# A change to a kernel

A Trainium2 kernel in Tile. Each change is traced through the code before it is run; then its result is given, and at the end why.

## The inputs

From the reference program:

~~~python
kernel_name = 'mk_adj_resnorm_d4_adj_512_a36b6e'
~~~

The reference program's inputs, by name, type and shape:

~~~text
x: float32 [2708, 512]
adj: float32 [2708, 2708]
L1_gnn_W_sa: float32 [512, 512]
L1_gnn_a_sa: float32 [1, 1024]
L1_gnn_W_gcnb: float32 [512, 512]
L1_gnn_b_gcnb: float32 [512]
L1_gnn_Wa: float32 [1, 1024]
L1_gnn_ba: float32 [1]
L1_gnn_Wb: float32 [1, 1024]
L1_gnn_bb: float32 [1]
L2_gnn_weight: float32 [4, 512, 512]
L3_gnn_W: float32 [512, 512]
L3_gnn_b: float32 [512]
~~~

## The kernel

This version passes the check below.

~~~python
from contextlib import ExitStack
import concourse.bass as bass
import concourse.tile as tile
from concourse import mybir
from concourse._compat import with_exitstack
from concourse.masks import make_identity
F32 = mybir.dt.float32
BF = mybir.dt.bfloat16
AF = mybir.ActivationFunctionType
ALU = mybir.AluOpType
P = 128
EPS = 1e-5
NH = 1354
KT = 11
RANGES = [(0, 384), (384, 384), (768, 256), (1024, 330)]
RANGES0 = [(768, 256), (0, 384), (384, 384), (1024, 330)]
PLAIN = dict(P1=0, P7=1, P5=2, P6=3, P2=4, P4=5, P3=6)
FIRST = [("11", "B11", "a"), ("12", "B21", "a"), ("11", "B12", "b"), ("12", "B22", "b"),
         ("21", "B11", "c"), ("22", "B21", "c"), ("21", "B12", "d"), ("22", "B22", "d")]
STAT = dict(P1="B11", P7="T3", P5="T1", P6="T2", P2="B21", P4="T4", P3="B22")
MOV = dict(P1="11", P7="s3", P5="21", P6="11", P2="12", P4="22", P3="12")
RING = 44
NTMP = 12
def wt(k):
    return min(P, NH - k * P) if k < KT else P
@with_exitstack
def gnn_kernel(ctx: ExitStack, tc: tile.TileContext, x, adjT, w_sa, a_sa, w_gcn, b_gcn, wab, bab, w_hop, w_out,
               b_out, out):
    nc = tc.nc
    N, D = x.shape
    NT = 2 * KT
    DC = D // P
    HD = D // 2
    assert N == 2 * NH and D == 512
    const = ctx.enter_context(tc.tile_pool(name="const", bufs=1))
    feat = ctx.enter_context(tc.tile_pool(name="feat", bufs=1))
    pool = ctx.enter_context(tc.tile_pool(name="pool", bufs=1))
    small = ctx.enter_context(tc.tile_pool(name="small", bufs=6))
    psum = ctx.enter_context(tc.tile_pool(name="psum", bufs=1, space=bass.MemoryType.PSUM))
    dram = ctx.enter_context(tc.tile_pool(name="dram", bufs=1, space=bass.MemoryType.DRAM))
    ident = const.tile([P, P], F32, name="ident")
    make_identity(nc, ident)
    ones_bf = const.tile([P, P], BF, name="ones_bf")
    nc.vector.memset(ones_bf, 1.0)
    ones_f = const.tile([P, 1], F32, name="ones_f")
    nc.vector.memset(ones_f, 1.0)
    neg_half = const.tile([P, 1], F32, name="neg_half")
    nc.vector.memset(neg_half, -0.5)
    neg_s = const.tile([P, NT], F32, name="neg_s")
    neg_s01 = const.tile([P, NT], F32, name="neg_s01")
    g_col = const.tile([P, NT], F32, name="g_col")
    nc.vector.memset(g_col, 0.0)
    gate_x = const.tile([P, NT, 2], F32, name="gate_x")
    gate = const.tile([P, NT, 2], F32, name="gate")
    rcol = const.tile([P, NT, 2], F32, name="rcol")
    rdeg = const.tile([P, NT], F32, name="rdeg")
    wab_sb = const.tile([P, 2 * DC, 2], F32, name="wab_sb")
    bab_sb = const.tile([P, 2], F32, name="bab_sb")
    vmat = const.tile([P, DC, 4], F32, name="vmat")
    def feature(nm):
        return [dram.tile([wt(t % KT), D], F32, name=f"{nm}{t}", tag=f"{nm}{t}") for t in range(NT)]
    X1, XB, X2, Y0, Y1, Y2, X3 = (feature(nm) for nm in ("X1_", "XB_", "X2_", "Y0_", "Y1_", "Y2_", "X3_"))
    X0 = [x[h * NH + k * P : h * NH + k * P + wt(k), :] for h in range(2) for k in range(KT)]
    OUT = [out[h * NH + k * P : h * NH + k * P + wt(k), :] for h in range(2) for k in range(KT)]
    X2T, X3T, SROW, DROW = ({(R0, h): dram.tile([c, w], F32, name=f"{nm}{R0}_{h}", tag=f"{nm}{R0}_{h}")
                             for R0, w in RANGES for h in range(2)}
                            for nm, c in (("X2T", D), ("X3T", D), ("SR", 2), ("DR", 1)))
    def bcast(src, n):
        return bass.AP(tensor=src.tensor, offset=src.offset, ap=[[0, P], [1, n]])
    def ring_tile(nm):
        return pool.tile([P, 384], F32, name=nm, tag="ring", bufs=RING)
    def tmp(nm):
        return pool.tile([P, 384], F32, name=nm, tag="tmp", bufs=NTMP)
    def trans(nm):
        return pool.tile([P, 384], F32, name=nm, tag="ring", bufs=RING)
    def nat(nm):
        return pool.tile([P, D], F32, name=nm, tag="nat", bufs=7)
    def mask_tile():
        return pool.tile([P, 384], BF, name="mask", tag="mask", bufs=3)
    def bank(nm, shape=None):
        return psum.tile(shape or [P, D], F32, name=nm, tag="x", bufs=8)
    events = []
    def at(pos, fn):
        events.append((pos, len(events), fn))
    X = {}
    def feat_tile(s, k):
        if k < KT:
            return feat.tile([P, HD], F32, name=f"{s}_{k}", tag=f"{s}_{k}")
        return feat.tile([P, HD], F32, name=f"{s}_{k}", tag=f"e{k}_0")
    EXT = {"T3": (1, 0), "T1": (1, 1), "T2": (2, 0), "B21": (2, 1), "T4": (3, 0), "B22": (3, 1)}
    ext = {}
    def ext_tile(s, k):
        if s == "B11":
            return feat.tile([P, HD], F32, name=f"eB{k}", tag=f"eB{k}")
        i, half = EXT[s]
        if (k, i) not in ext:
            ext[k, i] = feat.tile([P, D], F32, name=f"e{k}_{i}", tag=f"e{k}_{i}")
        return ext[k, i][:, half * HD : (half + 1) * HD]
    def load_w(src, k):
        ts = []
        for c in range(DC):
            t = feat.tile([P, D], F32, name=f"w{k}_{c}", tag=f"e{k}_{c}")
            nc.scalar.dma_start(out=t, in_=src[c * P : (c + 1) * P, :])
            ts.append(t)
        return ts
    def new_x(s, k):
        X[s, k] = feat_tile(s, k) if k < KT else ext_tile(s, k)
        return X[s, k]
    b12 = {}
    def x_sums(k):
        w = wt(k)
        b = b12.pop(k)
        b11, b21, b22 = (X[s, k] for s in ("B11", "B21", "B22"))
        for d, i, j in (("T1", b, b11), ("T2", b22, "T1"), ("T4", b21, "T2"), ("T3", b22, b)):
            j = X[j, k] if isinstance(j, str) else j
            o = b if d == "T3" and ("B12", k) in X else new_x(d, k)
            nc.vector.tensor_tensor(o[:w], i[:w], j[:w], ALU.subtract)
        X.pop(("B12", k), None)
    def b12_tile(k):
        b12[k] = pool.tile([P, HD], F32, name="b12", tag="b12", bufs=3)
        return b12[k]
    def x_source(src, k):
        if k < KT:
            lo, hi = src[k], src[KT + k]
        else:
            e = (k - KT) * P
            lo, hi = src[0][e : e + P, :], src[0][HD + e : HD + e + P, :]
        return lo[:, :HD], lo[:, HD:], hi[:, :HD], hi[:, HD:]
    def x_load(src, k, s, eng):
        w = wt(k)
        q = x_source(src, k)[("B11", "B12", "B21", "B22").index(s)]
        t = b12_tile(k) if s == "B12" else new_x(s, k)
        eng.dma_start(out=t[:w], in_=q)
    def next_x(base, src, direct, sums=0.95, halves=0.50):
        for k in range(KT):
            late = (k * P) >= RANGES[-1][0]
            q = nc.gpsimd
            f = k / KT
            if not late:
                at(base - 5.8 + f, lambda k=k: x_load(src, k, "B11", q))
                at(base - 1.8 + f, lambda k=k: x_load(src, k, "B21", q))
                at(base - 0.8 + f, lambda k=k: x_load(src, k, "B22", q))
                at(base - 0.8 + f, lambda k=k: x_load(src, k, "B12", q))
                at(base - 0.4 + f, lambda k=k: x_sums(k))
            else:
                at(base + halves + 0.05 * (k - 8), lambda k=k: x_load(src, k, "B21", q))
                at(base + halves + 0.01 + 0.05 * (k - 8), lambda k=k: x_load(src, k, "B22", q))
                if not direct:
                    at(base + 0.3 + 0.1 * (k - 8), lambda k=k: x_load(src, k, "B11", q))
                    at(base + 0.31 + 0.1 * (k - 8), lambda k=k: x_load(src, k, "B12", q))
                at(base + sums + 0.03 * (k - 8), lambda k=k: x_sums(k))
    def next_ext(base, src):
        for k in (KT, KT + 1):
            def go(k=k):
                ext.clear() if k == KT else None
                for s in ("B11",):
                    x_load([src], k, s, nc.scalar)
            at(base + 0.2, go)
            def rest(k=k):
                for s in ("B22", "B12", "B21"):
                    x_load([src], k, s, nc.scalar)
                x_sums(k)
            at(base + 1.05 + 0.2 * (k - KT), rest)
    def sweep(base, nk, ranges, prep=None, extra=None, done=None, evac=None, ext_src=None, lead=0.0, first=False,
              late=None, sums=False):
        A, spare = {}, {}
        for r, (R0, n) in enumerate(ranges):
            plain = first and r == 0
            pb = base + 7 * r - plain
            ph = PLAIN
            ks = range(nk)
            def load(ij, k, R0=R0, n=n, r=r, plain=plain):
                hi, hj = int(ij[0]) - 1, int(ij[1]) - 1
                w = wt(k)
                if plain and ij == "22" and k >= KT - 8:
                    i = k - (KT - 8)
                    if i % 2 == 0:
                        spare[i // 2] = feat.tile([P, D], F32, name="aw", tag=f"e{KT + 1}_{i // 2}")
                    t = spare[i // 2][:, i % 2 * HD : i % 2 * HD + n]
                else:
                    t = ring_tile("a" + ij)
                if k < KT:
                    j0 = hj * NH + k * P
                    src = adjT[j0 : j0 + w, hi * NH + R0 : hi * NH + R0 + n]
                else:
                    e = hj * HD + (k - KT) * P
                    src = ext_src[R0, hi][e : e + P, :]
                nc.sync.dma_start(out=t[:w, :n], in_=src)
                A[r, ij, k] = t
            def prepare(ij, k, r=r, R0=R0, n=n):
                prep(r, R0, n, int(ij[0]) - 1, int(ij[1]) - 1, k, A[r, ij, k])
            def comb(dst, a, b, op, k, n=n, r=r, R0=R0):
                w = wt(k)
                if dst == "s3":
                    A[r, "s3", k] = ring_tile("s3")
                nc.vector.tensor_tensor(A[r, dst, k][:w, :n], A[r, a, k][:w, :n], A[r, b, k][:w, :n], op)
                if sums and (dst, a) in (("21", "21"), ("12", "12")):
                    add_run(R0, int(dst == "21"), n, w, A[r, dst, k])
            when = {"11": (-1.0, 1.0), "21": (-0.4, 1.0), "22": (0.5, 1.0), "12": (2.4, 1.0)}
            cw = {"s3": 0.3, "s1": 1.1, "s2": 2.1, "s4": 5.05}
            pw = {ij: (p + 0.3, f) for ij, (p, f) in when.items()}
            if plain:
                when = {"11": (-4.0, 0.2), "12": (-3.8, 0.2), "21": (-2.4, 0.4), "22": (-1.6, 0.4)}
                pw = {"11": (-0.9, 0.6), "12": (-0.3, 0.6), "21": (1.5, 1.5), "22": (3.0, 1.5)}
            for ij in ("11", "21", "22", "12"):
                for k in ks:
                    p, f = when[ij]
                    at(pb + p - lead + f * k / nk, lambda ij=ij, k=k, load=load: load(ij, k))
                    if prep is not None and k < KT:
                        p, f = pw[ij]
                        at(pb + p + f * k / nk, lambda ij=ij, k=k, prepare=prepare: prepare(ij, k))
            for k in ks if not plain else ():
                f = 0.75 * k / nk
                at(pb + cw["s3"] + f, lambda k=k, comb=comb: comb("s3", "11", "21", ALU.subtract, k))
                at(pb + cw["s1"] + f, lambda k=k, comb=comb: comb("21", "21", "22", ALU.add, k))
                at(pb + cw["s2"] + f, lambda k=k, comb=comb: comb("11", "21", "11", ALU.subtract, k))
                at(pb + cw["s4"] + f, lambda k=k, comb=comb: comb("12", "12", "11", ALU.subtract, k))
            B = {}
            def step(p, k, k0, k1, B=B, n=n, r=r):
                home, start = {"P1": ("u", 1), "P6": ("u", 0), "P7": ("c", 1), "P4": ("c", 0), "P5": ("d", 1),
                               "P3": ("d", 0), "P2": ("a", 1)}[p]
                w = wt(k)
                for c in range(2):
                    if k == k0 and start:
                        B[home, c] = bank("acc" + home)
                    nc.tensor.matmul(B[home, c][:, :n], X[STAT[p], k][:w, c * P : (c + 1) * P],
                                     A[r, MOV[p], k][:w, :n], start=bool(start and k == k0), stop=k == k1,
                                     skip_group_check=True)
            def plain_step(i, k, B=B, n=n, r=r):
                ij, st, home = FIRST[i]
                w = wt(k)
                for c in range(2):
                    if k == 0 and i % 2 == 0:
                        B[home, c] = bank("acc" + home)
                    nc.tensor.matmul(B[home, c][:, :n], X[st, k][:w, c * P : (c + 1) * P], A[r, ij, k][:w, :n],
                                     start=i % 2 == 0 and k == 0, stop=i % 2 == 1 and k == nk - 1)
            if plain:
                for i in range(8):
                    for k in ks:
                        at(pb + i + k / nk, lambda i=i, k=k, step=plain_step: step(i, k))
            for p, i in ph.items() if not plain else ():
                order = list(ks)
                pos = {k: i + k / nk for k in ks}
                if p == "P1" and r == 0 and late is not None:
                    order = [k for k in ks if not 8 <= k < KT] + [8, 9, 10]
                    pos.update({k: i + j / nk for j, k in enumerate(order)})
                    pos.update({k: i + late + 0.05 * (k - 8) for k in (8, 9, 10)})
                for k in ks:
                    at(pb + pos[k], lambda p=p, k=k, step=step, o=order: step(p, k, o[0], o[-1]))
            T = {}
            C = {}
            def copy_out(nm, home, T=T, B=B, n=n):
                for c in range(2):
                    T[nm, c] = tmp(nm)
                    nc.scalar.copy(T[nm, c][:, :n], B[home, c][:, :n])
            def add(nm, t, other, h, e, T=T, B=B, C=C, n=n):
                for c in range(2):
                    o = B[other, c] if len(other) == 1 else T[other, c]
                    d = T[t, c] if nm == t else tmp(nm)
                    nc.vector.tensor_tensor(d[:, :n], T[t, c][:, :n], o[:, :n], ALU.add)
                    T[nm, c] = d
                    if h is not None:
                        C[h, 2 * e + c] = d
            e = 1.02
            if plain:
                def whole(home, h, e, C=C, B=B, n=n):
                    for c in range(2):
                        C[h, 2 * e + c] = tmp("C")
                        nc.scalar.copy(C[h, 2 * e + c][:, :n], B[home, c][:, :n])
                for i, (home, h, e) in enumerate((("a", 0, 0), ("b", 0, 1), ("c", 1, 0), ("d", 1, 1))):
                    at(pb + 2 * i + 2.02, lambda a=(home, h, e), f=whole: f(*a))
            else:
                at(pb + ph["P1"] + e + (late or 0 if r == 0 else 0), lambda f=copy_out: f("P1c", "u"))
                at(pb + ph["P7"] + e, lambda f=copy_out: f("W", "c"))
                at(pb + ph["P5"] + e, lambda f=add: f("W", "W", "d", None, None))
                at(pb + ph["P6"] + e, lambda f=copy_out: f("U2", "u"))
                at(pb + ph["P6"] + e + 0.02, lambda f=add: f("W", "W", "U2", 1, 1))
                at(pb + ph["P2"] + e, lambda f=add: f("P1c", "P1c", "a", 0, 0))
                at(pb + ph["P4"] + e, lambda f=add: f("C21", "U2", "c", 1, 0))
                at(pb + ph["P3"] + e, lambda f=add: f("U2", "U2", "d", 0, 1))
            if extra is not None:
                extra(pb, r, R0, n, A)
            for h in (1, 0):
                ts = list(range(R0 // P, (R0 + n + P - 1) // P))
                last = r == len(ranges) - 1
                p0 = pb + (6.08 if h else 7.06) if not plain else pb + (8.08 if h else 4.08)
                done(p0, 0.12 if last and not h else 0.3, last, R0, n, h, C,
                     [(h * KT + k, k * P - R0, wt(k)) for k in ts])
    def layernorm(dsts, y, w, on_scalar=False):
        st = small.tile([P, 6], F32, name="st")
        nc.vector.bn_stats(st[:w], y[:w])
        mv = small.tile([P, 2], F32, name="mv")
        nc.vector.bn_aggr(mv[:w], st[:w])
        rstd = small.tile([P, 2], F32, name="rstd")
        nc.vector.tensor_scalar(rstd[:w, 0:1], mv[:w, 1:2], EPS, None, ALU.add)
        nc.gpsimd.tensor_tensor(rstd[:w, 1:2], rstd[:w, 0:1], neg_half[:w], ALU.pow)
        if on_scalar:
            nc.vector.scalar_tensor_tensor(rstd[:w, 0:1], mv[:w, 0:1], -1.0, rstd[:w, 1:2], ALU.mult, ALU.mult)
        for d, c0, c1 in dsts:
            if on_scalar:
                nc.scalar.activation(d[:w], y[:w, c0:c1], AF.Identity, bias=rstd[:w, 0:1], scale=rstd[:w, 1:2])
                continue
            nc.vector.tensor_scalar(d[:w], y[:w, c0:c1], mv[:w, 0:1], rstd[:w, 1:2], ALU.subtract, ALU.mult)
    def targets(t, direct, nm):
        if direct:
            k = t % KT
            return [(new_x("B11", k), 0, HD), (b12_tile(k), HD, D)]
        o = nat(nm)
        return [(o, 0, D)]
    def store(dst, dsts, w):
        for d, c0, c1 in dsts:
            nc.gpsimd.dma_start(out=dst[:, c0:c1], in_=d[:w])
    def cols(dsts, c):
        for d, c0, c1 in dsts:
            if c0 <= c * P < c1:
                return d[:, c * P - c0 : (c + 1) * P - c0]
    def untranspose(C, h, lo, w):
        ps = bank("ps_n")
        for c in range(DC):
            nc.tensor.transpose(ps[:w, c * P : (c + 1) * P], C[h, c][:, lo : lo + w], ident)
        return ps
    def transposed(dsts, w):
        ps = bank("ps_t", [P, DC, P])
        for c in range(DC):
            nc.tensor.transpose(ps[:, c, :w], cols(dsts, c)[:w], ident[:w, :w])
        t = pool.tile([P, DC, P], F32, name="xT", tag="xT", bufs=2)
        nc.scalar.copy(t[:, :, :w], ps[:, :, :w])
        return t
    def dense(lhs, wts, w):
        ps = bank("ps_d")
        for c in range(DC):
            nc.tensor.matmul(ps[:w], lhs(c), wts[c], start=c == 0, stop=c == DC - 1)
        return ps
    def fetch(src, nm="ld"):
        t = nat(nm)
        nc.sync.dma_start(out=t[: src.shape[0]], in_=src)
        return t
    def store_T(dst, xT, lo, w):
        nc.gpsimd.dma_start(out=dst[:, lo : lo + w].rearrange("(c p) i -> p c i", p=P), in_=xT[:, :, :w])
    S = [28.0 * s for s in range(8)]
    row, run, rd = {}, {}, {}
    cnt = {}
    def tiles_of(R0, n):
        return list(range(R0 // P, (R0 + n + P - 1) // P))
    def count_tile(R0, n, h, i, t=None, on_vector=False):
        w = wt(i % KT)
        if t is None:
            t = trans("cl")
            j0 = (i // KT) * NH + (i % KT) * P
            nc.sync.dma_start(out=t[:w, :n], in_=adjT[j0 : j0 + w, h * NH + R0 : h * NH + R0 + n])
        m = mask_tile()
        if on_vector:
            nc.vector.tensor_scalar(m[:w, :n], t[:w, :n], 0.0, None, ALU.is_gt)
        else:
            nc.scalar.activation(m[:w, :n], t[:w, :n], AF.Sign)
            nc.scalar.activation(m[:w, :n], m[:w, :n], AF.Relu)
        if i == 0:
            cnt[h] = bank("cnt", [P, 4])
        for j, q in enumerate(tiles_of(R0, n)):
            wq = wt(q)
            nc.tensor.matmul(cnt[h][:wq, j : j + 1], m[:w, q * P - R0 : q * P - R0 + wq], ones_bf[:w, 0:1],
                             start=i == 0 and j == 0, stop=i == NT - 1, skip_group_check=True)
    def count_row(R0, n, h):
        ts = tiles_of(R0, n)
        r = small.tile([P, 2, 4], F32, name="r", bufs=2)
        ps = cnt.pop(h)
        pr = bank("pr")
        if wt(ts[-1]) < P:
            nc.vector.memset(r[:, 0, :], 1.0)
        for j, q in enumerate(ts):
            nc.vector.tensor_scalar(r[: wt(q), 0, j : j + 1], ps[: wt(q), j : j + 1], 1.0, None, ALU.max)
        m = len(ts)
        nc.gpsimd.tensor_tensor(r[:, 1, :m], r[:, 0, :m], neg_half.to_broadcast([P, m]), ALU.pow)
        for j, q in enumerate(ts):
            w = wt(q)
            nc.tensor.transpose(pr[:, q * P - R0 : q * P - R0 + w], r[:w, 1, j : j + 1].to_broadcast([w, P]),
                                ident[:w, :w])
        row[R0, h] = ring_tile("row")
        nc.scalar.copy(row[R0, h][:, :n], pr[:, :n])
    def add_run(R0, h, n, w, t):
        if (R0, h) not in run:
            run[R0, h] = ring_tile("run")
            nc.vector.tensor_copy(run[R0, h][:, :n], t[:, :n])
        else:
            nc.vector.tensor_tensor(run[R0, h][:w, :n], run[R0, h][:w, :n], t[:w, :n], ALU.add)
    def prep0(r, R0, n, h, hj, k, a):
        w = wt(k)
        t = trans("s")
        nc.vector.scalar_tensor_tensor(t[:w, :n], a[:w, :n], 0.0, row[R0, h][:w, :n], ALU.is_gt, ALU.mult)
        nc.vector.tensor_tensor(a[:w, :n], a[:w, :n], t[:w, :n], ALU.add)
        if r == 0:
            add_run(R0, h, n, w, a)
    def run_sums(R0, n, h, after, quarters=True):
        ps = bank("rs", [P, 4])
        t = run[R0, h] if h and quarters else run.pop((R0, h))
        if quarters and h == 0:
            o = run.pop((R0, 1))
            nc.vector.tensor_tensor(t[:, :n], t[:, :n], o[:, :n], ALU.add)
        ts = list(range(R0 // P, (R0 + n + P - 1) // P))
        for i, k in enumerate(ts):
            nc.tensor.matmul(ps[: wt(k), i : i + 1], t[:, k * P - R0 : k * P - R0 + wt(k)], ones_f, start=True,
                             stop=True)
        r = small.tile([P, 4], F32, name="rd", bufs=4)
        for i, k in enumerate(ts):
            after(r[: wt(k), i : i + 1], ps[: wt(k), i : i + 1], h * KT + k, wt(k))
            rd[h * KT + k] = r[:, i : i + 1]
    def extra0(pb, r, R0, n, A):
        if r == 0:
            for h in range(2):
                for i in range(NT):
                    q = f"{h + 1}{i // KT + 1}"
                    at(pb + (-3.7 + 0.05 * i if h == 0 else 0.2 + 0.05 * i),
                       lambda h=h, i=i, q=q: count_tile(R0, n, h, i, A[0, q, i % KT], h == 0))
                at(pb + (-2.0 if h == 0 else 1.4), lambda h=h: count_row(R0, n, h))
        if r + 1 < len(RANGES0):
            R1, n1 = RANGES0[r + 1]
            for h, p in ((0, 1.0), (1, 3.8)):
                for i in range(NT):
                    at(pb + p + 2.5 * i / NT, lambda i=i, h=h: count_tile(R1, n1, h, i))
                at(pb + p + 2.55, lambda h=h: count_row(R1, n1, h))
        def inverse(o, s, t, w):
            nc.vector.reciprocal(o, s)
        at(pb + (6.0 if r else 2.5), lambda: run_sums(R0, n, 0, inverse, r > 0))
        at(pb + (2.6 if r else 4.9), lambda: run_sums(R0, n, 1, inverse, r > 0))
    def done0(p0, dp, last, R0, n, h, C, tiles):
        for i, (t, lo, w) in enumerate(tiles):
            got = {}
            def a(t=t, got=got):
                got["x"] = fetch(X0[t])
            def b(t=t, lo=lo, w=w, got=got):
                ps = untranspose(C, h, lo, w)
                y = got["x"]
                nc.vector.scalar_tensor_tensor(y[:w], ps[:w], rd[t][:w], y[:w], ALU.mult, ALU.add)
                o = targets(t, last and not h, "o")
                layernorm(o, y, w, not last)
                store(X1[t], o, w)
                got["o"] = o
            def c(w=w, got=got):
                got["xT"] = transposed(got["o"], w)
            def d(t=t, lo=lo, w=w, got=got):
                ps = bank("pg", [P, 4])
                for c in range(DC):
                    nc.tensor.matmul(ps[:w], got["xT"][:, c, :w], vmat[:, c, :], start=c == 0, stop=c == DC - 1)
                q = slice(t, t + 1)
                nc.vector.tensor_scalar(neg_s[:w, q], ps[:w, 1:2], -1.0, None, ALU.mult)
                nc.vector.tensor_scalar(neg_s01[:w, q], ps[:w, 1:2], -0.01, None, ALU.mult)
                nc.vector.tensor_tensor(gate_x[:w, t, :], ps[:w, 2:4], bab_sb[:w], ALU.add)
                s = small.tile([P, 2], F32, name="s")
                nc.vector.tensor_copy(s[:w, 0:1], ps[:w, 0:1])
                nc.vector.tensor_scalar(s[:w, 1:2], ps[:w, 0:1], 0.01, None, ALU.mult)
                nc.vector.tensor_tensor(g_col[:w, q], s[:w, 0:1], s[:w, 1:2], ALU.max)
                nc.vector.tensor_tensor(rcol[:w, t, :], g_col[:w, q].to_broadcast([w, 2]), s[:w], ALU.subtract)
                for m in range(2):
                    nc.gpsimd.dma_start(out=SROW[R0, h][m : m + 1, lo : lo + w].rearrange("a i -> i a"),
                                        in_=rcol[:w, t, m : m + 1])
            p = p0 + dp * i
            at(p - 0.3, a)
            at(p, b)
            at(p + 0.5, c)
            at(p + 0.65, d)
    def start0():
        ws = load_w(w_sa, KT)
        nc.scalar.dma_start(out=wab_sb, in_=wab)
        nc.scalar.dma_start(out=bab_sb, in_=bcast(bab, 2))
        y = nat("vy")
        for n in range(2):
            v = nat("va")
            nc.scalar.dma_start(out=v, in_=bcast(a_sa[:, n * D : (n + 1) * D], D))
            for c in range(DC):
                nc.vector.scalar_tensor_tensor(y, ws[c], 1.0, v, ALU.mult, ALU.mult,
                                               accum_out=vmat[:, c, n : n + 1])
        for c in range(DC):
            nc.vector.tensor_copy(vmat[:, c, 2:4], wab_sb[:, DC + c, :])
    def x0_load(k, s):
        if s == "B12":
            X["B12", k] = b12[k] = X["T3", k] = feat_tile("T3", k)
            nc.sync.dma_start(out=b12[k][: wt(k)], in_=x_source(X0, k)[1])
        else:
            x_load(X0, k, s, nc.scalar if s == "B11" else nc.sync)
    for k in range(KT):
        f = k / KT
        at(-5.0 + f, lambda k=k: x0_load(k, "B11"))
        at(-4.5 + 0.3 * f, lambda k=k: x0_load(k, "B21"))
        at(-4.0 + 0.3 * f, lambda k=k: x0_load(k, "B12"))
        at(-3.0 + 0.3 * f, lambda k=k: x0_load(k, "B22"))
        at(6.0 + 0.9 * f, lambda k=k: x_sums(k))
    at(2.6, start0)
    sweep(S[0], KT, RANGES0, prep=prep0, extra=extra0, done=done0, first=True, lead=0.3, sums=True)
    next_x(S[1], X1, True)
    W = {}
    vec = {}
    def start1():
        W[1] = load_w(w_gcn, KT)
        vec[1] = const.tile([P, D], F32, name="vec", tag="vec")
        nc.scalar.dma_start(out=vec[1], in_=bcast(b_gcn, D))
    at(S[1] - 1.0, start1)
    deg = {}
    def extra1(pb, r, R0, n, A):
        ts = list(range(R0 // P, (R0 + n + P - 1) // P))
        def go(ij, k):
            h = int(ij[0]) - 1
            w = wt(k)
            m = mask_tile()
            nc.vector.tensor_scalar(m[:w, :n], A[r, ij, k][:w, :n], 0.0, None, ALU.not_equal)
            first = ij == "11" and k == 0
            if first:
                deg[r] = bank("deg", [P, 8])
            for i, q in enumerate(ts):
                wq = wt(q)
                nc.tensor.matmul(deg[r][:wq, 4 * h + i : 4 * h + i + 1], m[:w, q * P - R0 : q * P - R0 + wq],
                                 ones_bf[:w, 0:1], start=first and i == 0, stop=True, skip_group_check=True)
        for ij, p in (("11", -0.6), ("21", 0.05), ("22", 0.9), ("12", 4.1)):
            for k in range(KT):
                at(pb + p + 0.8 * k / KT, lambda ij=ij, k=k: go(ij, k))
        def end():
            for h in range(2):
                for i, q in enumerate(ts):
                    wq = wt(q)
                    o = rdeg[:wq, h * KT + q : h * KT + q + 1]
                    nc.vector.tensor_scalar(o, deg[r][:wq, 4 * h + i : 4 * h + i + 1], 1.0, None, ALU.max)
                    nc.vector.reciprocal(o, o)
                    nc.gpsimd.dma_start(out=DROW[R0, h][0:1, q * P - R0 : q * P - R0 + wq].rearrange("a i -> i a"),
                                        in_=o)
        at(pb + 5.0, end)
    def done1(p0, dp, last, R0, n, h, C, tiles):
        for i, (t, lo, w) in enumerate(tiles):
            def b(t=t, lo=lo, w=w):
                pz = bank("pz", [P, 2])
                for c in range(DC):
                    nc.tensor.matmul(pz[:w], C[h, c][:, lo : lo + w], wab_sb[:, c, :], start=c == 0,
                                     stop=c == DC - 1)
                nc.vector.tensor_tensor(gate[:w, t, :], pz[:w], gate_x[:w, t, :], ALU.add)
                nc.scalar.activation(gate[:w, t, :], gate[:w, t, :], AF.Sigmoid)
                px = dense(lambda c: C[h, c][:, lo : lo + w], W[1], w)
                y = nat("y")
                nc.vector.tensor_tensor(y[:w], px[:w], vec[1][:w], ALU.add)
                nc.scalar.mul(y[:w], y[:w], gate[:w, t, 1:2])
                nc.gpsimd.dma_start(out=XB[t], in_=y[:w])
            at(p0 + dp * i, b)
    sweep(S[1], KT, RANGES, extra=extra1, done=done1, late=0.85)
    eps_col = const.tile([P, NT], F32, name="eps_col")
    def start2():
        W[2] = load_w(w_sa, KT + 1)
        nc.scalar.activation(eps_col, g_col, AF.Exp)
        nc.vector.tensor_scalar(eps_col, eps_col, 1e-5, None, ALU.mult)
    at(S[2] - 1.9, start2)
    def start2b():
        W[3] = load_w(w_hop[3], KT)
    at(S[2] + 2.5, start2b)
    def prep2(r, R0, n, h, hj, k, a):
        w = wt(k)
        t = hj * KT + k
        e, f = trans("e"), trans("f")
        nc.scalar.activation(e[:w, :n], row[R0, h][0][:w, :n], AF.Exp, bias=neg_s[:w, t : t + 1])
        nc.scalar.activation(f[:w, :n], row[R0, h][1][:w, :n], AF.Exp, bias=neg_s01[:w, t : t + 1])
        nc.vector.tensor_tensor(e[:w, :n], e[:w, :n], f[:w, :n], ALU.min)
        nc.vector.scalar_tensor_tensor(a[:w, :n], a[:w, :n], 0.0, e[:w, :n], ALU.not_equal, ALU.mult)
    def extra2(pb, r, R0, n, A):
        def rows(h):
            row[R0, h] = [ring_tile("row") for _ in range(2)]
            for m in range(2):
                nc.sync.dma_start(out=row[R0, h][m][:, :n], in_=bcast(SROW[R0, h][m : m + 1, :], n))
        def share(o, s, t, w):
            nc.vector.tensor_tensor(o, s, eps_col[:w, t : t + 1], ALU.add)
            nc.vector.reciprocal(o, o)
            nc.vector.tensor_tensor(o, o, gate[:w, t, 0:1], ALU.mult)
        at(pb - 1.6, lambda: rows(0))
        at(pb - 1.0, lambda: rows(1))
        at(pb + 6.0, lambda: run_sums(R0, n, 0, share))
        at(pb + 2.6, lambda: run_sums(R0, n, 1, share))
    def done2(p0, dp, last, R0, n, h, C, tiles):
        gots = []
        for i, (t, lo, w) in enumerate(tiles):
            got = {}
            gots.append(got)
            def a(t=t, got=got):
                got["xb"] = fetch(XB[t])
            def b(t=t, lo=lo, w=w, got=got):
                px = dense(lambda c: C[h, c][:, lo : lo + w], W[2], w)
                y = got["xb"]
                nc.vector.scalar_tensor_tensor(y[:w], px[:w], rd[t][:w], y[:w], ALU.mult, ALU.add)
            def c(t=t, w=w, got=got):
                nc.scalar.activation(got["xb"][:w], got["xb"][:w], AF.Sigmoid)
            def d(t=t, w=w, got=got):
                got["x1"] = fetch(X1[t])
                y = got["x1"]
                nc.vector.tensor_tensor(y[:w], y[:w], got["xb"][:w], ALU.add)
                layernorm([(y, 0, D)], y, w)
                nc.gpsimd.dma_start(out=X2[t], in_=y[:w])
            def e(lo=lo, w=w, got=got):
                xT = transposed([(got["x1"], 0, D)], w)
                store_T(X2T[R0, h], xT, lo, w)
                got["xT"] = xT
            def f(t=t, w=w, got=got):
                ps = dense(lambda c: got["xT"][:, c, :w], W[3], w)
                o = targets(t, last and not h, "y0")
                for tl, c0, c1 in o:
                    nc.scalar.copy(tl[:w], ps[:w, c0:c1])
                store(Y0[t], o, w)
            m = len(tiles)
            g = min(dp, 0.28)
            p = p0 + g * i
            q = p0 + g * m + 0.02 + 0.04 * i
            at(p - 0.3, a)
            at(p, b)
            at(q, c)
            at(q + 0.1, d)
            at(q + 0.32 + 0.6 * dp * i, e)
            at(q + 0.5 + 0.6 * dp * i, f)
    sweep(S[2], KT, RANGES, prep=prep2, extra=extra2, done=done2, lead=0.3, sums=True)
    def hop_done(dst):
        def done(p0, dp, last, R0, n, h, C, tiles):
            for i, (t, lo, w) in enumerate(tiles):
                def b(t=t, lo=lo, w=w):
                    ps = untranspose(C, h, lo, w)
                    o = targets(t, last and not h, "y")
                    for tl, c0, c1 in o:
                        nc.scalar.copy(tl[:w], ps[:w, c0:c1])
                    store(dst[t], o, w)
                at(p0 + dp * i, b)
        return done
    def done5(p0, dp, last, R0, n, h, C, tiles):
        for i, (t, lo, w) in enumerate(tiles):
            got = {}
            def a(t=t, got=got):
                got["x"] = fetch(X2[t])
            def b(t=t, lo=lo, w=w, got=got):
                ps = untranspose(C, h, lo, w)
                y = got["x"]
                nc.vector.tensor_tensor(y[:w], ps[:w], y[:w], ALU.add)
                o = targets(t, last and not h, "o")
                layernorm(o, y, w)
                store(X3[t], o, w)
                got["o"] = o
            def c(lo=lo, w=w, got=got):
                store_T(X3T[R0, h], transposed(got["o"], w), lo, w)
            p = p0 + dp * i
            at(p - 0.3, a)
            at(p, b)
            at(p + 0.5, c)
    for s, hop, src, done in ((3, 2, Y0, hop_done(Y1)), (4, 1, Y1, hop_done(Y2)), (5, 0, Y2, done5)):
        next_x(S[s], src, True, *((1.3, 0.95) if s == 3 else (0.95, 0.5)))
        next_ext(S[s], w_hop[hop])
        sweep(S[s], KT + 2, RANGES, done=done, ext_src=X2T, late=1.4 if s == 3 else 0.85)
    next_x(S[6], X3, True)
    def start6():
        W[6] = load_w(w_out, KT)
        vec[6] = const.tile([P, D], F32, name="vec", tag="vec")
        nc.scalar.dma_start(out=vec[6], in_=bcast(b_out, D))
    at(S[6] + 2.0, start6)
    def extra6(pb, r, R0, n, A):
        def rows(h):
            row[R0, h] = ring_tile("row")
            nc.sync.dma_start(out=row[R0, h][:, :n], in_=bcast(DROW[R0, h], n))
        for h in range(2):
            at(pb + 3.0, lambda h=h: rows(h))
    def done6(p0, dp, last, R0, n, h, C, tiles):
        def pre(c):
            t = trans("x3T")
            nc.sync.dma_start(out=t[:, :n], in_=X3T[R0, h][c * P : (c + 1) * P, :])
            y = C[h, c]
            nc.vector.tensor_tensor(y[:, :n], y[:, :n], t[:, :n], ALU.add)
            nc.vector.tensor_tensor(y[:, :n], y[:, :n], row[R0, h][:, :n], ALU.mult)
            nc.vector.tensor_tensor(y[:, :n], y[:, :n], t[:, :n], ALU.add)
        order = (2, 3, 0, 1) if h else (0, 1, 2, 3)
        early = {(1, 2): -2.0, (1, 3): -1.9, (0, 0): -2.0, (0, 1): -1.9}
        for j, c in enumerate(order):
            at(p0 + early.get((h, c), 0.01 * j), lambda c=c: pre(c))
        for i, (t, lo, w) in enumerate(tiles):
            got = {}
            def a(t=t, got=got):
                got["x"] = fetch(X3[t])
            def b(t=t, lo=lo, w=w, got=got):
                px = dense(lambda c: C[h, c][:, lo : lo + w], W[6], w)
                y = nat("y")
                nc.vector.tensor_tensor(y[:w], px[:w], vec[6][:w], ALU.add)
                nc.vector.scalar_tensor_tensor(y[:w], y[:w], 0.0, got["x"][:w], ALU.max, ALU.add)
                layernorm([(y, 0, D)], y, w)
                nc.sync.dma_start(out=OUT[t], in_=y[:w])
            p = p0 + 0.2 + dp * i
            at(p - 0.3, a)
            at(p, b)
    sweep(S[6], KT, RANGES, extra=extra6, done=done6, late=0.85)
    for _, _, fn in sorted(events, key=lambda e: e[:2]):
        fn()
def kernel(x, adj, L1_gnn_W_sa, L1_gnn_a_sa, L1_gnn_W_gcnb, L1_gnn_b_gcnb, L1_gnn_Wa, L1_gnn_ba, L1_gnn_Wb,
           L1_gnn_bb, L2_gnn_weight, L3_gnn_W, L3_gnn_b):
    import numpy as np
    import concourse.bacc as bacc
    from concourse.bass_utils import run_bass_kernel_spmd
    def arr(v):
        return np.asarray(v)
    host = {
        "x": arr(x),
        "adjT": arr(adj).T,
        "w_sa": arr(L1_gnn_W_sa),
        "a_sa": arr(L1_gnn_a_sa),
        "w_gcn": arr(L1_gnn_W_gcnb),
        "b_gcn": arr(L1_gnn_b_gcnb).reshape(1, -1),
        "wab": np.stack([arr(L1_gnn_Wa).reshape(-1, P), arr(L1_gnn_Wb).reshape(-1, P)]).transpose(2, 1, 0),
        "bab": np.concatenate([arr(L1_gnn_ba), arr(L1_gnn_bb)]).reshape(1, 2),
        "w_hop": arr(L2_gnn_weight),
        "w_out": arr(L3_gnn_W),
        "b_out": arr(L3_gnn_b).reshape(1, -1),
    }
    nc = bacc.Bacc("TRN2", target_bir_lowering=False, num_devices=1)
    arrays, args = {}, []
    for name, a in host.items():
        a = np.ascontiguousarray(a)
        arrays[f"in_{name}"] = a
        args.append(nc.dram_tensor(f"in_{name}", a.shape, mybir.dt.from_np(a.dtype), kind="ExternalInput").ap())
    args.append(nc.dram_tensor("out_0", host["x"].shape, F32, kind="ExternalOutput").ap())
    with tile.TileContext(nc) as tc:
        gnn_kernel(tc, *args)
    r = run_bass_kernel_spmd(nc, [arrays], core_ids=[0])
    return r.results[0]["out_0"]
~~~

## The check

Each version is built for the chip and then run in the instruction-level simulator with its race detector on. The run must end, and the outputs must be finite and agree with the reference within bounds. A version can fail by a data race, a semaphore race, a deadlock, NaN or inf, wrong values, a read of memory that it has not written, or a refusal by the build. The simulator fills memory that was never written with NaN and refuses most reads of bytes that still belong to an earlier tile. Tile gives a tile its slot at its first write; tiles of one tag take their slots in the order in which the code first writes them, while other ready work may be reordered; a deadlock over slots is found when the kernel is built.

## Change 1, to the kernel above

~~~diff
--- before.py
+++ after.py
@@ -683,6 +683,13 @@
     sweep(S[6], KT, RANGES, extra=extra6, done=done6, late=0.85)
     for _, _, fn in sorted(events, key=lambda e: e[:2]):
         fn()
+    last = {}
+    for i in nc.cur_bb.bb.instructions:
+        if i.engine in last:
+            tc.add_manual_dep(i, last[i.engine].name,
+                              mybir.DependencyInfo(mybir.DependencyClass.NoSync, mybir.DependencyReason.DATA),
+                              reason="order of the list")
+        last[i.engine] = i
 def kernel(x, adj, L1_gnn_W_sa, L1_gnn_a_sa, L1_gnn_W_gcnb, L1_gnn_b_gcnb, L1_gnn_Wa, L1_gnn_ba, L1_gnn_Wb,
            L1_gnn_bb, L2_gnn_weight, L3_gnn_W, L3_gnn_b):
     import numpy as np
~~~

### Trace

1. One hunk, after the event loop. It walks `nc.cur_bb.bb.instructions` and, for each instruction whose engine already has a `last`, calls `tc.add_manual_dep(i, last[i.engine].name, ...)` with class NoSync. No buffer, shape, index or semaphore is edited. The affected resources are the order on every engine and, through it, the slots of tags such as `ring` (`RING = 44`), `nat` and `x`.

2. What does the edge do? Its reason is "order of the list", so each instruction is chained behind the previous one of its engine. Sync, scalar, vector, gpsimd and PE each keep the order of `sorted(events, ...)`. Until now ready work could pass an instruction waiting for a slot. NoSync adds no memory access and `i.engine` is the issuing engine, so values are untouched.

3. Is list order always feasible for the slots? A ring tile is freed only after its last accessor. If more than 44 are live in list order, a writer waits for an accessor later in the list, and that accessor's engine must be able to reach it. The sweep at S[2] (nk=11, lead=0.3) is the tight candidate, having rows and exp temporaries besides the loads.

4. Times relative to `pb`, range r≥1. Loads: "11" from -1.3, "21" from -0.7, "22" at 0.2+k/11. s3 combs: 0.3+0.75k/11. Rows: `row[R0, h] = [ring_tile("row") for _ in range(2)]` for both h gives 4 tiles; h=0 is needed by the "12" prep from 2.7, h=1 by the "22" prep up to about 1.7. `prep2` of "22" runs at 0.8+k/11 and takes `e` and `f` from the ring, freed by vector in the same event. Tiles "11" last until s4 at 5.05, "21" until P5 and s2 above 2, "22" until P4. Only P7 frees anything here: step k, at 1+k/11, is the last reader of s3[k]. The previous range's "12" tiles ended with P3 below 0.

5. First overflow: just before prep "22" k=1 (0.891), live = 11+11+8 of "22"+9 of s3+4 = 43. `e` is the 44th and `f` the 45th. `f` waits for P7 k=0 at 1.0, on PE, whose s3[0] is already written. PE reaches it, so that overflow alone is survivable.

6. Middle trip, prep "22" k=4 at 0.8+4/11 = 1.164. By then all "22" are allocated (k=10 at 1.109), all s3 (k=10 at 0.982), and `add_run` in s1 has made `run` at 1.1. Cumulative live without P7 frees: 11+11+11+11+4+1 = 49. Adding `e` makes 50, `f` 51. Six P7 steps must finish before `e` has a slot, seven before `f`. P7 k=5 is at 1.4545, k=6 at 1.545.

7. Does PE meet an obstacle before 1.4545? The preceding range's `done2` for h=0 has p0 = 7.06, which is 0.06 here. With m=3 and g=0.28, q = 0.06+0.84+0.02 = 0.92. Event `e` of tile 0 is at q+0.32 = 1.24: `transposed` ends in `nc.scalar.copy(t[:, :, :w], ps[:, :, :w])`. Event `f` of tile 0 is at q+0.5 = 1.42: `dense(lambda c: got["xT"][:, c, :w], W[3], w)` on PE reads that copy.

8. Closing the circle. PE has finished P7 k=0..4 (last at 1.364), five frees, and stands at the dense of 1.42. It needs the scalar copy at 1.24. Scalar, in list order, stands at the exp of 1.164, which needs a sixth free. That free is P7 k=5 at 1.4545, behind the dense on PE. With 49-5 = 44 slots held, none is left. No other release is available: the vector work holding "21" (s2 at 2.1) and "11" is later still.

9. Could the earlier kernel escape? There PE could issue P7 k=5 ahead of the waiting dense, or scalar could issue the copy ahead of the waiting exp. The new edges forbid both. Dropping the `run` tile still gives 48+2-5 = 45, so the block does not hang on one tile.

10. Other places: sweeps of nk=13 reach 13+13+7+13 = 46 at s3 k=12 (0.992), but P7 k=0 and k=1 follow directly, so that spot alone need not block. No race is introduced, since data dependencies remain.

11. Weighing: the cycle of step 8 is fixed by list order on any schedule honouring the edges. Slot deadlock is found while the kernel is built, before any value could be wrong. If the edge ran the other way it would contradict data dependencies and also form cycles. The forecast is a deadlock.

Verdict before the run: it deadlocks (chance of passing: 6 in 100).

### Result

The version deadlocked.

~~~text
DeadlockException: Deadlock detected!
Tile a22_1915 (needed by I-1916, InstDMACopy from kernel.py::188) is waiting for a slot of tag 'ring' of pool 'pool' (bufs=44); all of that tag's slots are held by a11_1514, a11_1518, a11_1522, a11_1526, a11_1537, a11_1548, a11_1566, a11_1582, a11_1598, a11_1614, a11_1630, a21_1573, a21_1589, a21_1605, a21_1628, a21_1644, a21_1658, a21_1674, a21_1684, a21_1700, a21_1729, a21_1741, a22_1736, a22_1748, a22_1776, a22_1785, a22_1794, a22_1812, a22_1836, a22_1848, a22_1866, a22_1886, row_1105, row_1504, run_1913, s3_1778, s3_1787, s3_1796, s3_1810, s3_1814, s3_1838, s3_1850, s3_1864, s3_1871.
If the tiles on a line above must be live at the same time, raise bufs= for their tag or give some of them another tag.
  line 720, in kernel: with tile.TileContext(nc) as tc:
~~~

## Trying a fix

The message names sweep 0, range 1, not the S[2] of steps 3 to 9: 11 a11, 11 a21, 10 a22, 2 row, 1 run and 9 s3 make 44. `a22_1915` is "22" k=10, at 1.109. P7 k=2 (1.182) would free a slot, but `last` chains PE behind the count matmul of 1.114, whose `cl` follows a22 in slot order. The peak must fit in list order; SBUF has hardly room for more ring tiles, so "22" and its readers move later. The chain forbids two `b12` patterns too (bufs=3). Before S[1], gpsimd waits at B12 k=4 for `x_sums(1)`, behind a layernorm whose pow gpsimd has yet to issue. At S[3], `x_sums(12)` precedes `x_sums(8)`, whose slot it needs.

~~~diff
--- before.py
+++ after.py
@@ -141,5 +141,5 @@
                 at(base - 1.8 + f, lambda k=k: x_load(src, k, "B21", q))
                 at(base - 0.8 + f, lambda k=k: x_load(src, k, "B22", q))
-                at(base - 0.8 + f, lambda k=k: x_load(src, k, "B12", q))
+                at(base - 0.6 + f, lambda k=k: x_load(src, k, "B12", q))
                 at(base - 0.4 + f, lambda k=k: x_sums(k))
             else:
@@ -161,5 +161,5 @@
                     x_load([src], k, s, nc.scalar)
                 x_sums(k)
-            at(base + 1.05 + 0.2 * (k - KT), rest)
+            at(base + 1.4 + 0.2 * (k - KT), rest)
     def sweep(base, nk, ranges, prep=None, extra=None, done=None, evac=None, ext_src=None, lead=0.0, first=False,
               late=None, sums=False):
@@ -197,6 +197,6 @@
                 if sums and (dst, a) in (("21", "21"), ("12", "12")):
                     add_run(R0, int(dst == "21"), n, w, A[r, dst, k])
-            when = {"11": (-1.0, 1.0), "21": (-0.4, 1.0), "22": (0.5, 1.0), "12": (2.4, 1.0)}
-            cw = {"s3": 0.3, "s1": 1.1, "s2": 2.1, "s4": 5.05}
+            when = {"11": (-1.0, 1.0), "21": (-0.4, 1.0), "22": (1.1, 1.0), "12": (2.4, 1.0)}
+            cw = {"s3": 0.3, "s1": 1.65, "s2": 2.1, "s4": 5.05}
             pw = {ij: (p + 0.3, f) for ij, (p, f) in when.items()}
             if plain:
@@ -510,5 +510,5 @@
                 nc.tensor.matmul(deg[r][:wq, 4 * h + i : 4 * h + i + 1], m[:w, q * P - R0 : q * P - R0 + wq],
                                  ones_bf[:w, 0:1], start=first and i == 0, stop=True, skip_group_check=True)
-        for ij, p in (("11", -0.6), ("21", 0.05), ("22", 0.9), ("12", 4.1)):
+        for ij, p in (("11", -0.6), ("21", 0.05), ("22", 1.5), ("12", 4.1)):
             for k in range(KT):
                 at(pb + p + 0.8 * k / KT, lambda ij=ij, k=k: go(ij, k))
~~~

With "22" loaded as P7 frees s3, the ring's list-order peak is about 40 in sweep 0, 43 in sweep 2 and 39 with nk=13. Preparation still precedes s1, and s1 precedes P5 and s2; the masks of sweep 1 follow their loads. At most three b12 tiles overlap. PSUM briefly wants nine banks at 4.0 in sweeps 0 and 1, but the scalar copy at 4.02 can free one. An overlooked overflow of another tag is the main risk; passing is likelier than not. Chance of passing: 70 in 100.

The patched version passed the check.

The run confirms that all five moved times together build and agree with the reference (not run on a chip). They cure the fault and keep the chain; no run tested a hunk alone, nor showed the `b12` cycles, which are recounted from the code. "43 in sweep 2" is one high: 22+13+4+1+2 = 42. Given up: earlier "22" loads and slack before P5. "The peak must fit in list order" is too strict: at 4.0 nine banks are wanted of eight, and the build passes, because PE's wait there ends with the scalar copy at 4.02, which needs only PE work already issued.

## Why change 1 failed

The rule, from the code and the message: under list order, the work that frees a slot must not stand, on its own engine, behind work that depends on the tile waiting for that slot, whether through its data or, as with `cl` here, through slot or queue order. Before the change, ready P7 work could pass the waiting count matmul on PE; the added `tc.add_manual_dep` edges forbid that.

On a chip. The build stops while the instructions are being ordered, so no program exists and nothing reaches a chip.

The trace in hindsight. Steps 2, 3 and 8 decided the verdict: per-engine list order makes a ring writer wait for a P7 release that PE cannot reach. The place was wrong: step 3's "tight candidate" is `S[2]`, while the build stopped in `S[0]`. Step 11 therefore rests on a cycle that was not the one reported. The counts of steps 5 to 8 recount correctly, but whether `S[2]` would stop there is not run, and the patched version moves those times. Step 10's "Other places" lists only the nk=13 sweeps; it leaves out `S[0]` with its `count_tile` loads, and the `b12` tag.

To carry over. When a change pins every engine to list order, count the live tiles of each shared tag in every sweep, earliest first. At each overflow, check whether the engine that frees the next slot has earlier work that depends on the blocked queue.
